# A change to a kernel

A Trainium2 kernel in raw Bass. Each change is traced through the code before it is run; then its result is given, and at the end why.

## The kernel

This version passes the check below. Parts that the changes do not touch are left out, as marked.

~~~python
import numpy as np
import concourse.bass as bass
from concourse import mybir
from contextlib import ExitStack
def attention_and_experts(nc, x, Wq, bq, Wk, bk, Wv, bv, Wo, bo, phase, weights, gate_w, w1, b1, w2, b2, out):
    f32, bf16, i32 = mybir.dt.float32, mybir.dt.bfloat16, mybir.dt.int32
    ALU, ACT, AX = mybir.AluOpType, mybir.ActivationFunctionType, mybir.AxisListType
    ds = bass.ds
    BATCH, SEQ, D = x.shape
    W, H = phase.shape
    HD = D // H
    E, _, DFF = w1.shape
    P = 128
    TOK = BATCH * SEQ
    TILES = TOK // P
    QT = SEQ // P
    SIDES = 2
    SIDE_B = BATCH // SIDES
    SIDE_TILES = TILES // SIDES
    SIDE_TOK = TOK // SIDES
    UNITS = SIDES * H
    BLK = QT * SEQ
    COLS = SIDE_B * BLK
    BANK = 512
# ... lines 25 to 28 left out
    SCALE = 1.0 / np.sqrt(HD)
# ... lines 30 to 32 left out
    PROD = PARTS * PARTS * HD
    MAXROW = 96
    STACK = MAXROW + PARTS
    VC = 32
    OC = HD + 1
    SLOTS = VC // OC
    LEAD = (SLOTS - 1) * OC
    GR = 4
    OTW = (BANK // P) * GR
# ... lines 42 to 50 left out
    TB = BANK // P
    NQ = TOK // BANK
    NQ_SIDE = NQ // SIDES
    CHUNKS = 4
    CH = TILES // CHUNKS
    WH = W // 2
# ... lines 57 to 59 left out
    with ctx:
        def sb(name, shape, dt=f32):
            return ctx.enter_context(nc.sbuf_tensor(name, shape, dt))
        def sem(name):
            return ctx.enter_context(nc.semaphore(name))
        ident = sb("ident", [P, P])
# ... lines 66 to 68 left out
        one_col = sb("one_col", [P, 1])
        order8, ebase = sb("order8", [P, E]), sb("ebase", [P, E])
        token_row = sb("token_row", [P, TILES])
# ... lines 72 to 76 left out
        iw_s = sb("iw_s", [P, W])
        cw = sb("cw", [P, UNITS * W])
        base = sb("base", [P, TILES, D])
        xnT = sb("xnT", [P, TOK])
        heads = xnT
        region = sb("region", [P, TOK])
        xn = region[:, :].rearrange("p (t d) -> p t d", d=D)
        Vall = sb("Vall", [P, UNITS * SIDE_TILES * HD])
# ... lines 85 to 87 left out
        PARTW = PARTS * BANK // 2
# ... lines 89 to 91 left out
        rest = [work[:, 2 * PARTW + i * BANK:2 * PARTW + (i + 1) * BANK] for i in range(2)]
# ... lines 93 to 99 left out
        lg = sb("lg", [P, 6, TILES * E])
        maskb = sb("maskb", [P, TILES * E], bf16)
        r = sb("r", [P, 10, TILES])
        idx_scatter, idx_gather = sb("idx_scatter", [P, TILES], i32), sb("idx_gather", [P, TILES], i32)
        Qs = [sb(f"Qs{i}", [P, SIDE_TOK], bf16) for i in range(2)]
        Ks = [sb(f"Ks{i}", [P, SIDE_TOK], bf16) for i in range(2)]
# ... lines 106 to 118 stand in the diff
        nm_rows = sb("nm_rows", [PARTS * SIDE_TILES, P], bf16)
        flag = sb("flag", [1, 1], i32)
# ... lines 121 to 126 stand in the diff
        small_in, const_ready = sem("small_in"), sem("const_ready")
        SMALL = 8 * 16
        def over(a, n):
            return a.unsqueeze(2).to_broadcast([P, a.shape[1], n])
        def load_stack(sp, u, par, c0=0, n=SIDE_TOK, done=None):
            rows = parts_dram[:, :, :, :, :].rearrange("k s f i c -> k (s f) i c")
            q, k = (rows[kind, ds(u * HD, HD), :, ds(c0, n)] for kind in range(2))
            (d_step, _), (i_step, _), (c_step, _) = k.ap
            to = slice(0, n) if done else slice(c0, c0 + n)
            sp.dma_start(Ks[par][0:PROD, to], bass.AP(k.tensor, k.offset, [[0, PARTS], [i_step, HD * PARTS], [c_step, n]])
                         ).then_inc(done or stack_in[par], 16)
            for i in range(PARTS):
                qi = q[:, i, :]
                sp.dma_start(Qs[par][i * PARTS * HD:(i + 1) * PARTS * HD, to],
                             bass.AP(qi.tensor, qi.offset, [[d_step, HD], [0, PARTS], [c_step, n]])).then_inc(done or stack_in[par], 16)
        def store_parts(sp, m):
            n, kind = m // 2, m % 2
            col = (n % NQ_SIDE) * BANK
            src = part0[m] if n < NQ_SIDE else part[m % 2]
            sp.dma_start(parts_dram[kind, n // NQ_SIDE, :, :, col:col + BANK], src).then_inc(parts_out[m // 4 if n < NQ_SIDE else m % 2], 16)
        def v_to_tiles(n, bank):
            side, ts = n // NQ_SIDE, (n % NQ_SIDE) * TB
            size = H * SIDE_TILES * HD
            dst = Vall[:, side * size:(side + 1) * size].rearrange("p (h t d) -> p t h d", h=H, d=HD)
            return nc.vector.tensor_tensor(dst[:, ts:ts + TB, :, :], bank[:, :].rearrange("p (t h d) -> p t h d", h=H, d=HD),
                                           bv_s[:, :].rearrange("p (h d) -> p h d", d=HD).unsqueeze(1).to_broadcast([P, TB, H, HD]), ALU.add)
        setup = ExitStack()
        with setup:
# ... lines 155 to 161 left out
            phase_s = scratch(W * H)
            ph = scratch(4 * W * H).rearrange("p (a b) -> p a b", a=4)
            stats = scratch(6 * TILES).rearrange("p (t s) -> p t s", s=6)
# ... lines 165 to 181 left out
            with nc.Block() as block:
                @block.sync
                def _(sp):
                    xv = x.rearrange("b (t p) d -> p (b t) d", p=P)
                    for c in range(CHUNKS):
                        sp.dma_start(base[:, c * CH:(c + 1) * CH, :], xv[:, c * CH:(c + 1) * CH, :]).then_inc(x_in[c], 16)
                        if c == 0:
                            for dst, src in ((wq_s, Wq), (wk_s, Wk)):
                                sp.dma_start(dst[:, :], src).then_inc(wqk_in, 16)
                    sp.dma_start(phase_s, phase.rearrange("w h -> (w h)").partition_broadcast(P)).then_inc(small_in, 16)
                    sp.dma_start(brow[:, 0:D], bq.rearrange("(a d) -> a d", a=1)).then_inc(small_in, 16)
                    sp.dma_start(brow[:, D:2 * D], bk.rearrange("(a d) -> a d", a=1)).then_inc(small_in, 16)
                    sp.dma_start(iw_s[:, :], weights.partition_broadcast(P)).then_inc(small_in, 16)
# ... lines 195 to 198 left out
                    for dst, src in ((wv_s, Wv), (wo_s, Wo)):
                        sp.dma_start(dst[:, :], src).then_inc(w_in, 16)
# ... lines 201 to 215 left out
                def _(pool):
                    pool.memset(one_col[:, :], 1.0).then_inc(root_table, 1)
                    pool.memset(zeros, 0.0).then_inc(const_ready, 1)
                    pool.memset(ident[:, :], 0.0).then_inc(pool_const, 1)
# ... lines 220 to 230 left out
                    for i in range(2):
                        pool.memset(Vst_blocks[i][:, :, HD:OC], 1.0).then_inc(pool_const, 1)
# ... lines 233 to 249 left out
                    nc.gpsimd.tensor_tensor(wsq[:, 0:D], wq_s[:, :], wq_s[:, :], ALU.mult).then_inc(w_squared, 1)
                    nc.gpsimd.tensor_tensor(wsq[:, D:2 * D], wk_s[:, :], wk_s[:, :], ALU.mult).then_inc(w_squared, 1)
# ... lines 252 to 269 left out
                def _(act):
                    act.dma_start(bq_s[:, :], bq.rearrange("(d a) -> d a", a=1)).then_inc(bias_in, 16)
                    act.dma_start(bk_s[:, :], bk.rearrange("(d a) -> d a", a=1)).then_inc(bias_in, 16)
                    def root(c, n=1):
                        act.wait_ge(var_ready, c + n)
                        s = slice(c * CH, (c + n) * CH)
                        nc.scalar.activation(ln[:, 1, s], ln[:, 0, s], ACT.Sqrt).then_inc(root_ready, 1)
# ... lines 277 to 279 left out
                    def copy_xT(n):
                        act.wait_ge(xT_made, n + 1)
                        nc.scalar.activation(xnT[:, n * BANK:(n + 1) * BANK], banks[n % 2][:, :], ACT.Copy).then_inc(xT_copied, 1)
# ... lines 283 to 308 left out
                def _(dve):
# ... lines 310 to 319 left out
                    def moments(c):
# ... lines 321 to 324 left out
                        nc.vector.tensor_scalar(ln[:, 0, s], mv[:, s, 1], EPS, None, ALU.add).then_inc(var_ready, 1)
                    def inverse_root(c, n=1):
# ... lines 327 to 330 left out
                        link(nc.vector.scalar_tensor_tensor(ln[:, 4, s], ln[:, 3, s], -0.5, ln[:, 0, s], ALU.mult, ALU.mult))
                        nc.vector.scalar_tensor_tensor(ln[:, 5, s], ln[:, 4, s], 1.5, ln[:, 2, s], ALU.add, ALU.mult).then_inc(rstd_ready, 1)
                    def normalise(c):
                        inverse_root(c)
                        dve.wait_ge(rstd_ready, c + 1)
                        for t in range(c * CH, (c + 1) * CH):
                            nc.vector.tensor_scalar(xn[:, t, :], base[:, t, :], mv[:, t, 0:1], ln[:, 5, t:t + 1],
                                                    ALU.subtract, ALU.mult).then_inc(xn_ready, 1)
# ... lines 339 to 344 left out
                    def rest_of(m):
# ... lines 346 to 348 left out
                        nc.vector.scalar_tensor_tensor(rest[m % 2], banks[2 + m % 4][:, :], (bq_s, bk_s)[m % 2][:, :],
                                                       part0[m][:, 0, :], ALU.add, ALU.subtract).then_inc(rest1, 1)
# ... lines 351 to 367 left out
                    link(nc.vector.scalar_tensor_tensor(bound[:, 2 * D:4 * D], brow, -1.0, brow, ALU.mult, ALU.max))
                    link(nc.vector.tensor_tensor(brow, bound[:, 0:2 * D], bound[:, 2 * D:4 * D], ALU.add))
                    link(nc.vector.reduce_max(one[:, 0:2], brow.rearrange("a (k p) -> a k p", p=D), AX.X))
                    link(nc.vector.tensor_tensor(one[:, 2:3], one[:, 0:1], one[:, 1:2], ALU.mult))
                    link(nc.vector.tensor_scalar(one[:, 3:4], one[:, 2:3], SCALE * HD, S_PLAIN, ALU.mult, ALU.is_lt))
                    link(nc.vector.tensor_copy(flag[:, :], one[:, 3:4]))
                @block.tensor
                def _(pe):
                    def turn_x(n):
# ... lines 377 to 379 left out
                        for i in range(TB):
                            ins = nc.tensor.transpose(banks[n % 2][:, i * P:(i + 1) * P], xn[:, n * TB + i, :], ident[:, :])
# ... lines 382 to 385 left out
                    for n in range(NQ_SIDE):
                        pe.wait_ge(xT_copied, n + 1)
                        for kind, w in enumerate((wq_s, wk_s)):
# ... lines 389 to 391 left out
                            nc.tensor.matmul(banks[2 + m % 4][:, :], w[:, :], xnT[:, n * BANK:(n + 1) * BANK],
# ... lines 393 to 396 left out
                    nc.tensor.matmul(banks[6][0:1, 0:2 * D], one_col[:, :], wsq, start=True, stop=True).then_inc(norms_made, 1)
# ... lines 398 to 405 left out
                    nc.tensor.transpose(banks[0][:, 0:E * FCH], gb_rows[:, 0, :], ident[0:E * FCH, 0:E * FCH])
                    nc.tensor.transpose(banks[0][:, E * FCH:E * FCH + E], gb_rows[0:E, 1, :], ident[0:E, 0:E]).then_inc(gb_turned, 1)
        att = ExitStack()
        with att:
            def asem(name):
                return att.enter_context(nc.semaphore(name))
            rows_in = [asem(f"rows_in{i}") for i in range(2)]
# ... lines 413 to 422 stand in the diff
                "route", "gate_in", "gate_exp", "mask_ready", "index_ready"))
            scattered, pool_comb, base_ready = asem("scattered"), asem("pool_comb"), asem("base_ready")
            gathered = [asem(f"gathered{c}") for c in range(CHUNKS)]
            fc_in = [asem(f"fc_in{i}") for i in range(2)]
            fc_out, stored0 = asem("fc_out"), asem("stored0")
            LOGITS = NQ_SIDE
# ... lines 429 to 433 left out
            def pool_side1(pool):
                for t in range(SIDE_TILES, TILES):
                    nc.gpsimd.tensor_scalar(xn[:, t, :], base[:, t, :], mv[:, t, 0:1], ln[:, 5, t:t + 1],
                                            ALU.subtract, ALU.mult).then_inc(xn1_ready, 1)
            def pe_side1(pe, w):
                if w < W // 2:
# ... lines 440 to 445 left out
                    for q in range(TB):
                        ins = nc.tensor.transpose(x_bank[c % 2][:, q * P:(q + 1) * P], xn[:, (NQ_SIDE + c) * TB + q, :], ident[:, :])
                    ins.then_inc(x_made, 1)
                else:
                    if w == W // 2:
                        pe.wait_ge(x_read, LOGITS)
                    share = TILES // (W // 2)
# ... lines 453 to 456 left out
            def dve_side1(dve, w):
                if w < W // 2 and w % 2 == 0:
# ... lines 459 to 461 left out
                    nc.vector.tensor_copy(xnT[:, n * BANK:(n + 1) * BANK], x_bank[c % 2][:, :]).then_inc(x_read, 1)
            def pe_qkv(pe, par, w):
                c4, phase_ = w // (W // 4), w % 4
                if phase_ == 0:
# ... lines 466 to 469 left out
                    nc.tensor.matmul(x_bank[i % 2][:, :], (wq_s, wk_s)[j % 2][:, :], xnT[:, n * BANK:(n + 1) * BANK],
# ... lines 471 to 479 left out
            def dve_qkv(dve, par, w):
# ... lines 481 to 484 left out
                if phase_ == 0:
                    dve.wait_ge(x_made, i + 1)
                    dve.wait_ge(parts_out[j % 2], 16 * (NQ_SIDE + j // 2))
                    nc.vector.tensor_scalar(p_[:, 0, :], x_bank[i % 2][:, :], (bq_s, bk_s)[j % 2][:, :], None, ALU.add).then_inc(part_step, 1)
                    dve.wait_ge(part_step, 2 * j + 1)
                    nc.vector.scalar_tensor_tensor(r_, x_bank[i % 2][:, :], (bq_s, bk_s)[j % 2][:, :], p_[:, 0, :],
                                                   ALU.add, ALU.subtract).then_inc(x_read, 1)
# ... lines 492 to 507 left out
            def pe_routing(pe, w):
                if w == 6:
                    pe.wait_ge(mask_ready, 1)
                    pe.wait_ge(x_read, C0)
                    for i, before in enumerate((below_b, ones_b)):
                        nc.tensor.matmul(x_bank[i][:, 0:TILES * E], before[:, :], maskb[:, :], start=True, stop=True).then_inc(x_made, 1)
            def dve_routing(dve, w):
# ... lines 515 to 521 left out
                if w == 0:
                    dve.wait_ge(x_made, C0)
                    nc.vector.tensor_copy(lg[:, 5, :], x_bank[LOGITS % 2][:, 0:TILES * E]).then_inc(x_read, 1)
                if w == 4:
                    dve.wait_ge(x_read, C0)
                    link(nc.vector.reduce_max(r[:, 0, :], g[5], AX.X))
                    nc.vector.tensor_tensor(g[0], g[5], over(r[:, 0, :], E), ALU.subtract).then_inc(gate_in, 1)
# ... lines 529 to 534 left out
                if w == 6:
# ... lines 536 to 539 left out
                    nc.vector.tensor_copy(lg[:, 0, E:TILES * E], x_bank[1][:, 0:(TILES - 1) * E]).then_inc(x_read, 2)
# ... lines 541 to 561 left out
                if w == 15:
# ... lines 563 to 565 left out
                    nc.vector.tensor_tensor(r[:, 0, :], r[:, 3, :], r[:, 6, :], ALU.mult).then_inc(index_ready, 1)
            links = {4: 2, 5: 2, 6: 2, 7: 2, 8: 2, 9: 2, 10: 2, 11: 2, 12: 3, 13: 4, 14: 5, 15: 1}
            ROUTED = [sum(links.get(v, 0) for v in range(w)) for w in range(W)]
            def act_gate(act):
                act.wait_ge(gate_in, 1)
                nc.scalar.activation(lg[:, 1, :], lg[:, 0, :], ACT.Exp).then_inc(gate_exp, 1)
            HALF_CH = CH // 2
            def pool_scatter(pool, c, after=None):
                if c == 0:
                    pool.wait_ge(index_ready, 3)
                for t in range(c * HALF_CH, (c + 1) * HALF_CH):
                    if after is not None:
                        pool.wait_ge(exp_done, after + 2 * (t % HALF_CH))
                    pool.indirect_dma_start(out=slots_dram, out_offset=bass.IndirectOffsetOnAxis(
                        ap=idx_scatter[:, t:t + 1], axis=0), in_=xn[:, t, :], in_offset=None).then_inc(scattered, 16)
            def sp_expert_in(sp, e, par):
                sp.dma_start(e_x[par], slots_dram[ds(e * CAP, CAP), :].rearrange("(t p) d -> p t d", p=P)).then_inc(fc_in[par], 16)
                w1_rows = w1.rearrange("e d f -> (e d) f")
                w2_rows = w2.rearrange("e f d -> (e f) d")
                sp.dma_start(e_w1[par], w1_rows[ds(e * D, D), :]).then_inc(fc_in[par], 16)
                sp.dma_start(e_w2[par], w2_rows[ds(e * DFF, DFF), :].rearrange("(f p) d -> p f d", p=P)).then_inc(fc_in[par], 16)
                sp.dma_start(e_b2[par][:, :], b2.rearrange("e d -> (e d)")[ds(e * D, D)].partition_broadcast(P)).then_inc(fc_in[par], 16)
            def sp_expert_out(sp, e):
                sp.wait_ge(x_read, (e + 1) * EI + X0)
                sp.dma_start(expert_dram[ds(e * CAP, CAP), :].rearrange("(t p) d -> p t d", p=P), e_o).then_inc(fc_out, 16)
            def pe_expert(pe, e, pair_e, par, w):
# ... lines 592 to 600 left out
                elif w < 2 + 2 * FCH:
                    f, half = (w - 2) // 2, (w - 2) % 2
# ... lines 603 to 613 left out
            def dve_expert(dve, e, par, w):
# ... lines 615 to 621 left out
                elif w < 2 + 2 * FCH:
                    f, half = (w - 2) // 2, (w - 2) % 2
# ... lines 624 to 632 left out
            def pool_gather(pool, c, after=None):
                if c == 0:
                    pool.wait_ge(fc_out, 16 * (E + 1))
                for t in range(c * HALF_CH, (c + 1) * HALF_CH):
                    if after is not None:
                        pool.wait_ge(exp_done, after + 2 * (t % HALF_CH))
# ... lines 639 to 641 left out
            def pool_combine(pool, c):
                s = slice(c * CH, (c + 1) * CH)
                nc.gpsimd.tensor_tensor(base[:, s, :], base[:, s, :], bo_s[:, :].unsqueeze(1).to_broadcast([P, CH, D]),
                                        ALU.add).then_inc(pool_comb, 1)
                pool.wait_ge(gathered[c], 16 * CH)
                nc.gpsimd.tensor_tensor(got[:, s, :], got[:, s, :], over(r[:, 0, s], D), ALU.mult).then_inc(pool_comb, 1)
                pool.wait_ge(pool_comb, 2 * (c + 1))
                nc.gpsimd.tensor_tensor(base[:, s, :], base[:, s, :], got[:, s, :], ALU.add).then_inc(base_ready, 1)
            hv = heads[:, :].rearrange("p (t f) -> p t f", f=D)
            hT0 = region[:, 0:BANK]
            OUT_STEPS = W // 2
            def pe_output(pe, n, w):
                i = XO + 2 * n
                if w == 0:
                    pe.wait_ge(x_read, i)
                    for q in range(TB):
                        ins = nc.tensor.transpose(x_bank[0][:, q * P:(q + 1) * P], hv[:, n * TB + q, :], ident[:, :])
# ... lines 659 to 664 left out
            def dve_output(dve, n, w):
# ... lines 666 to 670 left out
                if w == 2:
                    dve.wait_ge(x_made, i + 2)
                    b = base[:, n * TB:(n + 1) * TB, :]
                    nc.vector.tensor_tensor(b, b, x_bank[1][:, :].rearrange("p (t d) -> p t d", d=D), ALU.add).then_inc(x_read, 1)
# ... lines 675 to 680 left out
            def load_rows(sp, u, par):
                sp.wait_ge(nm_copied, u + 2)
                for i in range(PARTS):
                    sp.dma_start(Qs[par][MAXROW + i:MAXROW + i + 1, :].rearrange("a (t c) -> a t c", c=P),
                                 nm_rows[i * SIDE_TILES:(i + 1) * SIDE_TILES, :]).then_inc(rows_in[par], 16)
# ... lines 686 to 692 left out
            def pe_scores(pe, no, par, p, rr):
                pe.wait_ge(sc_read, no + p + 1)
                for qt in range(QT):
                    ins = nc.tensor.matmul(sc_bank[rr][:, qt * SEQ:(qt + 1) * SEQ], Qs[par][0:PROD, ds(p * SEQ + qt * P, P)],
                                           Ks[par][0:PROD, ds(p * SEQ, SEQ)], start=True, stop=True)
                ins.then_inc(sc_made, 1)
            def dve_scores(dve, no, par, p, rr):
                dve.wait_ge(sc_made, no + p + 1)
                nc.vector.reduce_max(negmax[par][:, ds(p * QT, QT)], sc_bank[rr][:, :].rearrange("p (t k) -> p t k", k=SEQ),
# ... lines 702 to 705 left out
            def transposed_products(par, p, rr):
                for kt in range(QT):
                    ins = nc.tensor.matmul(sc_bank[rr][:, kt * SEQ:(kt + 1) * SEQ], Ks[par][0:STACK, ds(p * SEQ + kt * P, P)],
                                           Qs[par][0:STACK, ds(p * SEQ, SEQ)], start=True, stop=True)
                ins.then_inc(sc_made, 1)
            def dve_transposed(dve, no, par, p, rr):
                dve.wait_ge(sc_made, no + p + 1)
                nc.vector.tensor_copy(T[par][:, ds(p * BANK, BANK)], sc_bank[rr][:, :]).then_inc(sc_read, 1)
            def dve_split(dve, no, u, par):
                n = SIDE_TILES
                dve.wait_ge(sc_read, no + SIDE_B + 2)
                dve.wait_ge(nm_turned, u + 1)
                nc.vector.tensor_copy(nm_parts[:, 0:n], negmax[par][:, :]).then_inc(split, 1)
                dve.wait_ge(split, 4 * u + 1)
                nc.vector.tensor_tensor(nm_rest[:, :], negmax[par][:, :], nm_parts[:, 0:n], ALU.subtract).then_inc(split, 1)
                dve.wait_ge(split, 4 * u + 2)
# ... lines 722 to 728 stand in the diff
            def dve_turn_max(dve, pair, par):
                u = 2 * pair + par
                if not (isinstance(pair, int) and u == 0):
                    dve.wait_ge(rows_in[1 - par], ROWS * (pair + par))
                dve.wait_ge(nm_turned, u + 2)
                nc.vector.tensor_copy(nm_rows[:, :], bank_b[0:PARTS * SIDE_TILES, 0:P]).then_inc(nm_copied, 1)
            def pe_products(pe, u, par, w, rr):
                q = GROUP_OF[w]
                slot, bank = w - FIRST_OF[q], pv_bank[q % 2]
                opens, closes = slot == 0, w == LAST_OF[q]
                pe.wait_ge(v_staged, u + 1)
                pe.wait_ge(exp_done, u * W + w + 1)
                if opens:
                    pe.wait_ge(pv_copied, u * GROUPS + q + 1)
                for half in range(2):
                    for kt in range(QT):
                        for j in range(GR):
                            blk = (2 * j + half) * QT + kt
                            at = LEAD + blk * VC - slot * OC
                            ins = nc.tensor.matmul(bank[VC * j:VC * (j + 1), half * SEQ:(half + 1) * SEQ], Vst[par][:, at:at + VC],
                                                   Pr[rr][:, blk * SEQ:(blk + 1) * SEQ], start=opens and half == 0 and kt == 0,
                                                   stop=closes and half == 1 and kt == QT - 1)
                ins.then_inc(pv_done, 1)
            def dve_products(dve, u, q):
                dve.wait_ge(pv_done, u * W + LAST_OF[q] + 1 + 2)
                dve.wait_ge(turned, u * GROUPS + q + 1)
# ... lines 755 to 806 stand in the diff
            FIRST_OF = (0, 3, 6, 8, 11, 14)
            LAST_OF = (2, 5, 7, 10, 13, 15)
# ... lines 809 to 819 stand in the diff
                for phase, w0, w1_ in (PHASES0 if first else PHASES):
                    for w in range(w0, w1_):
                        step(phase, w, w - w0, w % 2)
                        if w == WH:
                            after(None)
                    after(phase)
            FIRST, SECOND, PLAIN, EXPERT, FINAL = range(5)
            KINDS = ([FIRST, SECOND] + [PLAIN] * (EPAIR - 2) + [EXPERT] * (E // 2)
                     + [PLAIN] * (LAST - EPAIR - E // 2) + [FINAL])
            def units(unit):
                for pair, kind in enumerate(KINDS):
                    for par in range(2):
                        unit(pair, par, kind)
            def plain_tensor(pe):
                pe.sem_inc(pv_done, 2)
                pe.sem_inc(turned, 2)
                pe.sem_inc(nm_turned, 1)
                for u in range(2):
                    pe.wait_ge(stack_in[u], LOADS * (2 - u))
                    for p in range(SIDE_B):
                        if u == 1 and p == EARLY:
                            pe.wait_ge(rows_in[0], ROWS)
                            for q in range(SIDE_B):
                                if q % 2 == 0 and q:
                                    pe.wait_ge(t0_copied, q // 2)
                                else:
                                    pe.wait_ge(sc_read, T0_NO + q // 2 + q % 2 + 1)
                                transposed_products(0, q, q % 2)
                        pe_scores(pe, 2 * SIDE_B if u and p >= EARLY else SIDE_B * u, u, p, p % 2)
                    pe_turn_max(pe, u)
                def unit(pair, par, kind):
                    u = 2 * pair + par
                    two, one = kind != FINAL, kind != FINAL or par == 0
# ... lines 853 to 858 stand in the diff
                                pe_scores(pe, pair_no(u, 0), par, k * A_PAIRS + c, c % 2)
                        if phase == B and one:
                            pe.wait_ge(rows_in[1 - par], ROWS * (pair + 1 + par))
                            pe_transposed(pe, pair_no(u, 1, two), 1 - par, k, rr)
                        if kind == FIRST:
                            (pe_side1, pe_routing)[par](pe, w)
                        elif kind == SECOND:
                            pe_qkv(pe, par, w)
                        elif kind == EXPERT:
                            pe_expert(pe, u - EU, pair - EPAIR, par, w)
                        elif kind == FINAL:
# ... lines 870 to 884 stand in the diff
                        if u == 1 and p == EARLY:
                            for q in range(1, SIDE_B, 2):
                                dve_transposed(dve, T0_NO, 0, q, q % 2)
                            dve.wait_ge(t0_copied, SIDE_B // 2)
                            dve.sem_inc(sc_read, SIDE_B // 2)
                        dve_scores(dve, 2 * SIDE_B if u and p >= EARLY else SIDE_B * u, u, p, p % 2)
                    dve_split(dve, 2 * SIDE_B * u, u, u)
                    dve_turn_max(dve, 0, u)
                def unit(pair, par, kind):
                    u = 2 * pair + par
                    two, one = kind != FINAL, kind != FINAL or par == 0
                    first = kind == FIRST and par == 0
# ... lines 897 to 902 stand in the diff
                        if phase == B and one:
                            dve.wait_ge(exp_done, W * u + 1)
                            dve_transposed(dve, pair_no(u, 1, two), 1 - par, k, rr)
                        if kind == FIRST:
                            (dve_side1, dve_routing)[par](dve, w)
                        elif kind == SECOND:
                            dve_qkv(dve, par, w)
                        elif kind == EXPERT:
                            dve_expert(dve, u - EU, par, w)
                        elif kind == FINAL:
# ... lines 913 to 934 stand in the diff
                def unit(pair, par, kind):
                    u = 2 * pair + par
                    if kind == FIRST and par == 0:
                        act.wait_ge(sc_read, T0_NO + SIDE_B + 2)
                    elif kind == FINAL and par == 1:
                        act.wait_ge(sc_read, pair_no(u, 0) - SIDE_B + 2)
                    for half in range(2):
                        if half == 0:
                            if kind == FIRST and par == 1:
                                act.wait_ge(sc_read, pair_no(0, 1) + SIDE_B + 2)
                            elif kind != FIRST and not (kind == FINAL and par == 1):
                                act.wait_ge(sc_read, pair_no(u, 0) + 2)
                        for w in range(half * WH, (half + 1) * WH):
                            act_step(act, u * W + w, par, w % 2)
                        if kind == FIRST and par == 1 and half == 0:
# ... lines 950 to 964 stand in the diff
                            pool_scatter(pool, c, paced)
                        c = 2 * (u - CU) + half
                        if 0 <= c < 2 * CHUNKS:
                            pool_gather(pool, c, paced)
# ... lines 969 to 985 stand in the diff
                    load_rows(sp, u, u)
                def unit(u, par, e=None, next_expert=False):
                    sp.wait_ge(sc_made, pair_no(u, 0))
                    load_stack(sp, u + 2, par)
                    if e is not None:
                        sp_expert_out(sp, e)
                    if next_expert:
                        sp_expert_in(sp, e + 2, 1 - par)
                    load_rows(sp, u + 2, par)
# ... lines 995 to 1007 left out
                for u in range(4, EU):
                    unit(u, u % 2)
                sp.wait_ge(scattered, 16 * TILES)
# ... lines 1011 to 1015 left out
                for e in range(E):
                    unit(EU + 1 + e, (e + 1) % 2, e, next_expert=e + 2 < E)
                for u in range(EU + E + 1, 2 * LAST):
                    unit(u, u % 2)
                sp_output(sp)
                for i in range(2):
                    sp.wait_ge(rows_in[i], ROWS * UNITS // 2)
                    sp.wait_ge(stack_in[i], LOADS * (UNITS // 2 + 1 - i))
# ... lines 1024 to 1028 left out
            g_in, g_start, g_scores, g_angle, g_sine, g_exp, g_sum, g_chain, g_turned, g_copied, g_out, g_done = (asem(n) for n in (
# ... lines 1030 to 1032 left out
            def general_tiles(eng, tile):
                with eng.Fori(0, UNITS) as u:
                    with eng.Fori(0, SIDE_B) as b:
                        tile(u, b, (u * SIDE_B + b) * QT)
            def general_sync(sp):
# ... lines 1038 to 1043 left out
                sp.wait_ge(g_in, LOADS * UNITS * SIDE_B)
            def general_tensor(pe):
                pe.sem_inc(g_scores, QT)
                def tile(u, b, n0):
                    for qt in range(QT):
# ... lines 1049 to 1054 left out
                        for kt in range(QT):
                            ins = nc.tensor.transpose(banks[1][:, kt * P:(kt + 1) * P], g_acc[:, kt * P:(kt + 1) * P], ident[:, :])
                        ins.then_inc(g_turned, 1)
                        pe.wait_ge(g_copied, n + 1)
                        for kt in range(QT):
                            ins = nc.tensor.matmul(banks[2][:, 0:HD], g_accT[:, kt * P:(kt + 1) * P],
                                                   Vall[:, ds(u * SIDE_TILES * HD + (b * QT + kt) * HD, HD)], start=kt == 0, stop=kt == QT - 1)
                        ins.then_inc(g_out, 1)
                general_tiles(pe, tile)
            def general_scalar(act):
                def tile(u, b, n0):
                    for qt in range(QT):
                        with act.Fori(0, W) as w:
# ... lines 1068 to 1071 left out
                            nc.scalar.activation(g_p, g_y, ACT.Exp, bias=g_col[:, 0:1], accum_out=g_col[:, 1:2]).then_inc(g_exp, 1)
                general_tiles(act, tile)
            def general_vector(dve):
                dve.sem_inc(g_done, 1)
                def tile(u, b, n0):
                    for qt in range(QT):
# ... lines 1078 to 1081 left out
                        with dve.Fori(0, W) as w:
# ... lines 1083 to 1103 left out
                            nc.vector.scalar_tensor_tensor(g_acc, g_p, g_col[:, 3:4], g_acc, ALU.mult, ALU.add).then_inc(g_sum, 1)
# ... lines 1105 to 1108 left out
                        first = u * HD + (u // H) * (SIDE_TILES - 1) * D + (b * QT + qt) * D
                        nc.vector.tensor_copy(heads[:, ds(first, HD)], banks[2][:, 0:HD]).then_inc(g_done, 1)
# ... lines 1111 to 1121 left out
            def all_general_sync(sp):
                sp_side1(sp, 0, PARTS1)
                sp.wait_ge(scattered, 16 * TILES)
# ... lines 1125 to 1131 left out
            def all_general_tensor(pe):
# ... lines 1133 to 1144 left out
                pe.wait_ge(g_done, UNITS * SIDE_B * QT + 1)
# ... lines 1146 to 1167 left out
            def all_general_gpsimd(pool):
                pool.sem_inc(fc_out, 16)
# ... lines 1170 to 1193 left out
        with fin:
# ... lines 1195 to 1202 left out
            with nc.Block() as block:
# ... lines 1204 to 1232 left out
                def _(dve):
                    for n in range(N):
                        dve.wait_ge(o_made, n + 1)
                        b = base[:, T0 + n * TB:T0 + (n + 1) * TB, :]
                        nc.vector.tensor_tensor(b, b, banks[2 + n % 2][:, :].rearrange("p (t d) -> p t d", d=D), ALU.add).then_inc(o_added, 1)
# ... lines 1238 to 1263 left out
~~~

## The check

Each version is built for the chip and then run in the instruction-level simulator with its race detector on. The run must end, and the outputs must be finite and agree with the reference within bounds. A version can fail by a data race, a semaphore race, a deadlock, NaN or inf, wrong values, a read of memory that it has not written, or a refusal by the build. The simulator fills memory that was never written with NaN and refuses most reads of bytes that still belong to an earlier tile. The race detector takes semaphore waits and drains, with what follows from them, as order. Queue order serves between TensorE's matmuls and transposes, except in the row-tile case below; on another engine it does not order a compute instruction's write after an earlier compute instruction's read, whatever the distance. It also counts as data races, when nothing orders them, two engines on one PSUM bank and 32-partition quadrant, reads included; two matmuls from different row tiles of one tiling mode into one bank and quadrant; and two Pool instructions in which different Q7 cores both read or both write the same 16 partitions, the cores being counted from each operand's start partition. A wait on an engine's compute instruction covers its earlier compute instructions. Most reads of SBUF or PSUM bytes last written under another tensor's name are refused, padding included.

## Change 1, to the kernel above

~~~diff
--- before.py
+++ after.py
@@ -106,13 +106,11 @@
         Vst = [sb(f"Vst{i}", [P, LEAD + SIDE_TILES * VC]) for i in range(2)]
         Vst_blocks = [v[:, LEAD:LEAD + SIDE_TILES * VC].rearrange("p (t c) -> p t c", c=VC) for v in Vst]
         pv_s = [sb(f"pv_s{i}", [P, BANK]) for i in range(2)]
-        OT = [sb(f"OT{i}", [P, WH * OTW * OC]) for i in range(2)]
-        rsum = [sb(f"rsum{i}", [P, WH * OTW]) for i in range(2)]
-        gain = sb("gain", [P, WH * OTW])
-        terms = sb("terms", [P, WH + 1, OTW * HD])
-        flat_terms = terms[:, :, :].rearrange("p w a -> p (w a)")
-        mv = flat_terms[:, 0:2 * TILES].rearrange("p (t s) -> p t s", s=2)
-        ln = flat_terms[:, 2 * TILES:8 * TILES].rearrange("p (a t) -> p a t", a=6)
+        rsum = sb("rsum", [P, SLOTS, OTW])
+        gain = sb("gain", [P, SLOTS, OTW])
+        terms = [sb(f"terms{i}", [P, SLOTS, OTW * HD]) for i in range(2)]
+        mv = sb("mv", [P, TILES, 2])
+        ln = sb("ln", [P, 6, TILES])
         negmax = [sb(f"negmax{i}", [P, SIDE_TILES]) for i in range(2)]
         nm_rest = sb("nm_rest", [P, SIDE_TILES])
         nm_parts = sb("nm_parts", [P, P], bf16)
@@ -121,6 +119,7 @@
         banks = [ctx.enter_context(nc.psum_tensor(f"bank{i}", [P, BANK], f32)) for i in range(7)]
         bank_b = ctx.enter_context(nc.psum_tensor("bank_b", [P, 2 * BANK], bf16))
         pv_bank, tr_bank, sc_bank, x_bank = banks[0:2], banks[2], banks[3:5], banks[5:7]
+        sum_bank = bank_b[:, BANK:BANK + 2 * OTW * HD].bitcast(f32)
         stack_in = [sem(f"stack_in{i}") for i in range(2)]
         LOADS = (1 + PARTS) * 16
         parts_out = [sem(f"parts_out{i}") for i in range(2)]
@@ -413,10 +412,11 @@
             ROWS = PARTS * 16
             sc_made, sc_read = asem("sc_made"), asem("sc_read")
             split, nm_turned, nm_copied = asem("split"), asem("nm_turned"), asem("nm_copied")
-            v_staged, exp_done, pv_done, pv_copied, turned, turned_copied = (asem(n) for n in (
-                "v_staged", "exp_done", "pv_done", "pv_copied", "turned", "turned_copied"))
-            rsum_ready, half_read, summed, pool_step = asem("rsum_ready"), asem("half_read"), asem("summed"), asem("pool_step")
-            last_half, exp_table, t0_copied = asem("last_half"), asem("exp_table"), asem("t0_copied")
+            v_staged, exp_done, pv_done, pv_copied, turned = (asem(n) for n in (
+                "v_staged", "exp_done", "pv_done", "pv_copied", "turned"))
+            inverted, gain_ready, terms_ready, terms_summed, summed = (asem(n) for n in (
+                "inverted", "gain_ready", "terms_ready", "terms_summed", "summed"))
+            exp_table, t0_copied = asem("exp_table"), asem("t0_copied")
             x_made, x_read = asem("x_made"), asem("x_read")
             xn1_ready, part_step, side_parts = asem("xn1_ready"), asem("part_step"), asem("side_parts")
             route, gate_in, gate_exp, mask_ready, index_ready = (asem(n) for n in (
@@ -722,7 +722,9 @@
                 nc.vector.tensor_copy(nm_parts[:, n:2 * n], nm_rest[:, :]).then_inc(split, 1)
                 dve.wait_ge(split, 4 * u + 3)
                 nc.vector.tensor_tensor(nm_parts[:, 2 * n:3 * n], nm_rest[:, :], nm_parts[:, n:2 * n], ALU.subtract).then_inc(split, 1)
-            def pe_turn_max(pe, u):
+            def pe_turn_max(pe, u, heads_before=0):
+                if heads_before:
+                    pe.wait_ge(summed, heads_before)
                 pe.wait_ge(split, 4 * u + 4)
                 pe.wait_ge(nm_copied, u + 1)
                 nc.tensor.transpose(bank_b[:, 0:P], nm_parts[:, :], identb[:, :]).then_inc(nm_turned, 1)
@@ -755,52 +757,43 @@
                 nc.vector.tensor_copy(pv_s[q % 2][:, :], pv_bank[q % 2][:, :]).then_inc(pv_copied, 1)
             def pe_turn(pe, u, q):
                 pe.wait_ge(pv_copied, u * GROUPS + q + 1 + 2)
-                pe.wait_ge(turned_copied, u * GROUPS + q + 1)
+                if u or q:
+                    pe.wait_ge(terms_ready, u * GROUPS + q)
                 for i in range(BANK // P):
                     ins = nc.tensor.transpose(tr_bank[:, i * P:(i + 1) * P], pv_s[q % 2][:, i * P:(i + 1) * P], ident[:, :])
                 ins.then_inc(turned, 1)
             def dve_turned(dve, u, q):
-                half, size = FIRST_OF[q] // WH, LAST_OF[q] - FIRST_OF[q] + 1
-                dve.wait_ge(half_read, 2 * u + half + 1)
-                dve.wait_ge(turned, u * GROUPS + q + 1 + 2)
-                w = FIRST_OF[q] - half * WH
-                dst = OT[half][:, w * OTW * OC:(w + size) * OTW * OC].rearrange("p (s a c) -> p a s c", s=size, c=OC)
-                src = tr_bank[:, :].rearrange("p (a c) -> p a c", c=VC)[:, :, 0:size * OC].rearrange("p a (s c) -> p a s c", c=OC)
-                nc.vector.tensor_copy(dst, src).then_inc(turned_copied, 1)
-            def dve_row_sums(dve, u, half):
-                dve.wait_ge(turned_copied, GROUPS * u + GROUPS // 2 * (half + 1) + 1)
-                row_sums = OT[half][:, :].rearrange("p (a c) -> p a c", c=OC)[:, :, HD:OC]
-                nc.vector.reciprocal(rsum[half][:, :].rearrange("p (a b) -> p a b", b=1), row_sums).then_inc(rsum_ready, 1)
+                n, size = u * GROUPS + q, LAST_OF[q] - FIRST_OF[q] + 1
+                slots = tr_bank[:, :].rearrange("p (a c) -> p a c", c=VC)[:, :, 0:size * OC].rearrange("p a (s c) -> p s a c", c=OC)
+                weight = over(iw_s[:, FIRST_OF[q]:LAST_OF[q] + 1], OTW)
+                dve.wait_ge(turned, n + 1 + 2)
+                nc.vector.reciprocal(rsum[:, 0:size, :].unsqueeze(3), slots[:, :, :, HD:OC]).then_inc(inverted, 1)
+                dve.wait_ge(inverted, n + 1)
+                nc.vector.tensor_tensor(gain[:, 0:size, :], rsum[:, 0:size, :], weight, ALU.mult).then_inc(gain_ready, 1)
+                dve.wait_ge(gain_ready, n + 1)
+                if n >= 2:
+                    dve.wait_ge(terms_summed, n - 1)
+                nc.vector.tensor_tensor(terms[n % 2][:, 0:size, :].rearrange("p s (a d) -> p s a d", d=HD), slots[:, :, :, 0:HD],
+                                        gain[:, 0:size, :].unsqueeze(3).to_broadcast([P, size, OTW, HD]), ALU.mult).then_inc(terms_ready, 1)
+            def pe_sum(pe, u, q):
+                n = u * GROUPS + q
+                pe.wait_ge(terms_ready, n + 1)
+                if q == 0:
+                    pe.wait_ge(nm_copied, min(u + 2 if u else 1, UNITS - 1) + 2)
+                    if u:
+                        pe.wait_ge(summed, u)
+                for w in range(FIRST_OF[q], LAST_OF[q] + 1):
+                    ins = nc.tensor.matmul(sum_bank, ident[:, :], terms[n % 2][:, w - FIRST_OF[q], :], start=w == 0, stop=w == W - 1)
+                ins.then_inc(terms_summed, 1)
+            def dve_heads(dve, u):
+                dve.wait_ge(terms_summed, (u + 1) * GROUPS)
+                at = u * HD + (u // H) * (SIDE_TILES - 1) * D
+                dst = heads[:, ds(at, (SIDE_TILES - 1) * D + HD)]
+                dst = bass.AP(dst.tensor, dst.offset, [dst.ap[0], [D, BANK // P], [GR * D, GR], [1, HD]])
+                nc.vector.tensor_copy(dst, sum_bank.rearrange("p (q j d) -> p q j d", j=GR, d=HD)).then_inc(summed, 1)
             def act_step(act, g, par, rr):
                 act.wait_ge(pv_done, g + 1)
                 nc.scalar.activation(Pr[rr][:, :], T[par][:, :], ACT.Exp, scale=cw[:, ds(g, 1)]).then_inc(exp_done, 1)
-            def sum_half(eng, ops, step, first, u, half):
-                a = WH * OTW
-                eng.wait_ge(rsum_ready, 2 * u + half + 1)
-                ops.tensor_tensor(gain[:, :].rearrange("p (w a) -> p w a", a=OTW), rsum[half][:, :].rearrange("p (w a) -> p w a", a=OTW),
-                                  over(iw_s[:, half * WH:(half + 1) * WH], OTW), ALU.mult).then_inc(step, 1)
-                eng.wait_ge(step, first + 1)
-                o = OT[half][:, :].rearrange("p (a c) -> p a c", c=OC)[:, :, 0:HD]
-                ops.tensor_tensor(terms[:, 0:WH, :].rearrange("p w (a d) -> p (w a) d", d=HD), o, over(gain[:, :], HD),
-                                  ALU.mult).then_inc(half_read, 1)
-                eng.wait_ge(half_read, 2 * u + half + 3)
-                n, k = WH // 2, 1
-                while n > 1:
-                    ops.tensor_tensor(terms[:, 0:n, :], terms[:, 0:n, :], terms[:, n:2 * n, :], ALU.add).then_inc(step, 1)
-                    n, k = n // 2, k + 1
-                    eng.wait_ge(step, first + k)
-                if half == 0:
-                    ops.tensor_tensor(terms[:, WH, :], terms[:, 0, :], terms[:, 1, :], ALU.add).then_inc(step, 1)
-                    return k + 1
-                ops.tensor_tensor(terms[:, 0, :], terms[:, 0, :], terms[:, 1, :], ALU.add).then_inc(step, 1)
-                eng.wait_ge(step, first + k + 1)
-                at = u * HD + (u // H) * (SIDE_TILES - 1) * D
-                dst = heads[:, ds(at, (SIDE_TILES - 1) * D + HD)]
-                dst = bass.AP(dst.tensor, dst.offset, [dst.ap[0], [D, BANK // P], [GR * D, GR], [1, HD]])
-                x_, y_ = (terms[:, i, :].rearrange("p (q j d) -> p q j d", j=GR, d=HD) for i in (0, WH))
-                ops.tensor_tensor(dst, x_, y_, ALU.add).then_inc(summed, 1)
-                return k + 1
-            HALF_STEPS = WH.bit_length()
             def stage_v(pool, u, par):
                 nc.gpsimd.tensor_copy(Vst_blocks[par][:, :, 0:HD], Vall[:, ds(u * SIDE_TILES * HD, SIDE_TILES * HD)]
                                       .rearrange("p (t d) -> p t d", d=HD)).then_inc(v_staged, 1)
@@ -809,11 +802,13 @@
             GROUPS = len(FIRST_OF)
             GROUP_OF = tuple(sum(w > last for last in LAST_OF) for w in range(W))
             TURN_AT = {min(last + 1, W - 1): q for q, last in enumerate(LAST_OF)}
+            SUM_AT = {last + 2: q for q, last in enumerate(LAST_OF) if last + 2 < W}
             A, B, C, D_ = range(4)
             PHASES = ((A, 0, W // 4), (B, W // 4, 3 * W // 4), (C, 3 * W // 4, W))
             PHASES0 = ((D_, 0, 2), (B, 2, 2 + SIDE_B), (A, 2 + SIDE_B, W - 2), (C, W - 2, W))
             A_PAIRS = SIDE_B // (W // 4)
             LAST = UNITS // 2 - 1
+            MAX_AT = 4
             EPAIR = 4
             EU = 2 * EPAIR
             def run_steps(step, after, first):
@@ -853,6 +848,10 @@
                     first = kind == FIRST and par == 0
                     def step(phase, w, k, rr):
                         pe_products(pe, u, par, w, rr)
+                        if w == 0 and u:
+                            pe_sum(pe, u - 1, GROUPS - 1)
+                        if w == 1 and u == 1:
+                            pe_turn_max(pe, 2, 1)
                         if phase == A and two:
                             pe.wait_ge(stack_in[par], LOADS * (pair + 3 - par))
                             for c in range(A_PAIRS):
@@ -870,15 +869,16 @@
                             pe_output(pe, 2 * par + w // OUT_STEPS, w % OUT_STEPS)
                         if w in TURN_AT:
                             pe_turn(pe, u, TURN_AT[w])
-                    def after(phase):
-                        if phase == (C if first else B) and two:
-                            pe_turn_max(pe, u + 2)
-                    run_steps(step, after, first)
+                        if w == MAX_AT and two and not first:
+                            pe_turn_max(pe, u + 2, u)
+                        if w in SUM_AT:
+                            pe_sum(pe, u, SUM_AT[w])
+                    run_steps(step, lambda phase: None, first)
                 units(unit)
+                pe_sum(pe, UNITS - 1, GROUPS - 1)
             def plain_vector(dve):
                 dve.sem_inc(sc_read, 2)
                 dve.sem_inc(pv_copied, 2)
-                dve.sem_inc(turned_copied, 1)
                 dve.sem_inc(nm_copied, 1)
                 for u in range(2):
                     for p in range(SIDE_B):
@@ -897,6 +897,10 @@
                     def step(phase, w, k, rr):
                         if w in TURN_AT:
                             dve_products(dve, u, TURN_AT[w])
+                        if w == 1 and u:
+                            dve_heads(dve, u - 1)
+                        if w == 2 and u == 1:
+                            dve_turn_max(dve, 1, 0)
                         if phase == A and two:
                             for c in range(A_PAIRS):
                                 dve_scores(dve, pair_no(u, 0), par, k * A_PAIRS + c, c % 2)
@@ -913,22 +917,17 @@
                             dve_output(dve, 2 * par + w // OUT_STEPS, w % OUT_STEPS)
                         if w in TURN_AT:
                             dve_turned(dve, u, TURN_AT[w])
+                        if w == MAX_AT and two and not first:
+                            dve_turn_max(dve, pair + 1, par)
                     def after(phase):
                         if phase == A and two:
                             dve_split(dve, pair_no(u, 0), u + 2, par)
-                        if phase is None:
-                            dve_row_sums(dve, u, 0)
-                        if phase == (C if first else B) and two:
-                            dve_turn_max(dve, pair + 1, par)
-                        if phase == C:
-                            dve_row_sums(dve, u, 1)
                     run_steps(step, after, first)
                 units(unit)
-                dve.wait_ge(pool_step, HALF_STEPS * (2 * UNITS - 1))
-                sum_half(dve, nc.vector, last_half, 0, UNITS - 1, 1)
+                dve_heads(dve, UNITS - 1)
                 dve.wait_ge(summed, UNITS)
             def plain_scalar(act):
-                nc.scalar.activation(gain[:, 0:1], one_col[:, :], ACT.Exp).then_inc(exp_table, 1)
+                nc.scalar.activation(gain[:, 0, 0:1], one_col[:, :], ACT.Exp).then_inc(exp_table, 1)
                 for q in range(0, SIDE_B, 2):
                     act.wait_ge(sc_made, T0_NO + q + 1)
                     nc.scalar.activation(T[0][:, q * BANK:(q + 1) * BANK], sc_bank[0][:, :], ACT.Copy).then_inc(t0_copied, 1)
@@ -950,15 +949,13 @@
                             act_gate(act)
                 units(unit)
             def plain_gpsimd(pool):
-                pool.sem_inc(half_read, 2)
                 pool.wait_ge(exp_table, 1)
                 pool.wait_ge(xn1_ready, SIDE_TILES)
                 pool.sem_inc(fc_out, 16)
                 for u in range(2):
                     stage_v(pool, u, u)
-                def unit(u, par, last=False):
-                    for half in range(1 if last else 2):
-                        sum_half(pool, nc.gpsimd, pool_step, HALF_STEPS * (2 * u + half), u, half)
+                def unit(u):
+                    for half in range(2):
                         paced = u * W + WH * half + 10
                         c = 2 * u + half - 3
                         if 0 <= c < 2 * CHUNKS:
@@ -969,17 +966,13 @@
                             if c % 2:
                                 pool_combine(pool, c // 2)
                 CU = EU + E + 1
-                for u in range(H):
-                    unit(u, u % 2)
+                for u in range(2 * LAST):
+                    unit(u)
                     stage_next(pool, u)
-                for u in range(H, 2 * LAST):
-                    unit(u, u % 2)
-                    stage_v(pool, u + 2, u % 2)
-                unit(UNITS - 2, 0)
-                unit(UNITS - 1, 1, last=True)
             def stage_next(pool, u):
                 if u == H - 2:
                     pool.wait_ge(x_read, X0)
+                pool.wait_ge(pv_done, (u + 1) * W + 2)
                 stage_v(pool, u + 2, u % 2)
             def plain_sync(sp):
                 for u in range(2):
~~~

### Trace

1. Hunks, in order.
- Buffers: `OT` is dropped. `rsum` and `gain` become `[P, SLOTS, OTW]`, `terms` becomes two tiles, and `mv` and `ln` get their own tensors.
- PSUM: `sum_bank`, an f32 view of the upper part of `bank_b`.
- Semaphores: `turned_copied`, `rsum_ready`, `half_read`, `pool_step`, `last_half` go; `inverted`, `gain_ready`, `terms_ready`, `terms_summed` come.
- `pe_turn_max` gains a wait on `summed`.
- `dve_turned` scales straight out of `tr_bank`; `pe_sum` adds by identity matmul; `dve_heads` evacuates; `sum_half` goes.
- `SUM_AT` and `MAX_AT` are added.
- PE and DVE loops: the max turn moves to w = 4, or to unit 1 for unit 2's maxima.
- ACT's table warm-up writes `gain[:, 0, 0:1]`.
- Pool: no sums; `stage_next` waits on `pv_done`.

2. Shapes. OTW = 4·4 = 16. The groups have sizes 3, 3, 2, 3, 3, 2, so SLOTS is 3, which fits HD = 8, OC = 9. `terms` then has 3·128 f32 per tile. `sum_bank` takes bf16 columns 512 to 767, bytes 1024 to 1535 of a 2 KiB bank, and its view is 128 f32 wide. The matmul is f32 by f32, 128 by 128, within one bank. SBUF shrinks: two `OT` tiles of 4608 bytes go, while the new tensors are small. The space question closes.

3. Operands. `slots` has p, s, a, c: three free dims. Reciprocal and multiply each take one PSUM input, with `gain` in SBUF, and the outputs are f32 in SBUF. Vector may read PSUM once per instruction, so these are legal.

4. Are `rsum`, `gain` and `terms` safe on reuse? Reads after writes are guarded by `inverted` n+1, `gain_ready` n+1 and, on PE, `terms_ready` n+1. The reciprocal of group n overwrites `rsum` read at n−1. It waits `turned` n+3; with 2 preset, that is PE's turn n, which itself waited `terms_ready` n, hence group n−1's multiply, and that multiply had waited `gain_ready`. The same chain covers `gain` and the overwrite of `tr_bank`. `terms[n % 2]` waits `terms_summed` n−1, the sum of group n−2. For n = 0 and 1 nothing precedes. Every reuse has a wait behind it.

5. Does that last wait ever run ahead of PE's program? TURN_AT is {3:0, 6:1, 8:2, 11:3, 14:4, 15:5}; SUM_AT is {4:0, 7:1, 9:2, 12:3, 15:4}, and group 5 is summed at w = 0 of the next unit. Group 2 at w = 8 needs sum 0 (w = 4); group 5 at w = 15 needs sum 3 (w = 12); the next group 0 at w = 3 needs sum 4 (w = 15 before); the next group 1 at w = 6 needs sum 5 (w = 0). At w = 15 PE turns group 5 after its products and only then sums group 4, which is ready from w = 14. No cycle.

6. Does a max transpose break an open sum? The Trainium skill's PSUM page says that a transpose of 2-byte elements clears the bank's written-bits, so a transpose into `bank_b` between two accumulating matmuls would lose partial sums. The group of unit u opens at w = 4 (`start=w == 0`) and closes at w = 0 of unit u+1. For u ≥ 1, `pe_turn_max(pe, u + 2, u)` stands before `SUM_AT` in the same step and waits `summed` ≥ u, which is after the evacuation of unit u−1. Unit 0 skips it (`not first`); unit 1 makes it at w = 1, after sum 5 of unit 0 at w = 0, waiting `summed` 1. No group is open at any transpose.

7. Bank conflicts in `bank_b`. DVE copies maxima v and takes `nm_copied` to v+2 with 1 preset. `pe_sum` with q = 0 waits 3 at u = 0 (v = 1 copied), u+4 afterwards (v = u+2), and 33 at u = 30 and 31 (v = 31). It also waits `summed` u. `pe_turn_max` waits `nm_copied` u+1, the copy of the previous one. DVE's readers wait `nm_turned` or `terms_summed`. PE and DVE never meet there.

8. Deadlock around unit 1 on PE and DVE. PE w = 0: products, sum 5, stack wait, scores. DVE w = 1: `dve_heads(0)`, then PE w = 1 transposes maxima 2 (split 12 came after phase A of unit 0). DVE w = 2 copies, `nm_copied` 4. After w = 3, `dve_split` for 3 wants `nm_turned` 4: preset 1 plus three turns. At w = 4 maxima 3 follow; PE's phase B wants `rows_in[0]` at 2·ROWS, the rows of unit 2. In order between these two engines.

9. What of the sync engine? `unit` issues `load_stack(sp, u + 2, par)` and then `load_rows(sp, u + 2, par)`, which waits `nm_copied` u+4. PE at unit 1, w = 0 waits `stack_in[1]` at 2·LOADS, the stack of unit 3. If that stack were queued behind `load_rows` of unit 2, SP would wait for `nm_copied` 4, which needs PE w = 1, behind PE's own stack wait: a cycle. The calls for u = 0 to 3 lie in lines 995 to 1007, left out. That stack needs only unit 0's phase B finished, so an order that avoids the cycle exists; the printed lines do not decide it. It stays an open risk.

10. Steady units: at unit 2, stack 4 stands behind rows of 3, copied at unit 1, w = 4. The last max turn is at u = 29. This is fine.

11. Pool. `stage_next` for u waits `pv_done` (u+1)·16+2, with 2 preset, so all products of unit u have read `Vst[u % 2]`. It runs to u = 29, staging 31. Removing the sums leaves scatter and gather with their waits on `index_ready`, `fc_out` and `exp_done`; no remaining printed wait names a removed semaphore.

12. `heads` aliases `xnT`. Units below H write side 0, whose Q, K and V projections ended in the setup block; the first of these writes, `dve_heads(0)`, waits `terms_summed` 6, which PE raises in unit 1, after all its steps of unit 0. Units 16 and up write side 1, long after the PE reads, which DVE followed through `x_made`. `pe_output` reads side 0 late; PE has by then waited `summed` in each `pe_sum` with q = 0. The tail is `pe_sum(31, 5)`, `dve_heads(31)`, `summed` 32. The values match: weight over row sum, times product, summed over 16 w.

13. ACT's warm-up write of `gain` precedes DVE's through `exp_done`, `pv_done` and `turned`. `mv` and `ln` are written in the setup block under their own names.

14. Weighing: the riskiest new access is the running sum in `bank_b` beside the max transposes, closed by `pe.wait_ge(summed, heads_before)` and the `nm_copied` wait in `pe_sum`. Nothing printed is a certain fault. The only serious alternative is a hang at unit 1 through the hidden SP order of step 9. The forecast is a pass, with a deadlock as runner-up.

Verdict before the run: it passes the check (chance of passing: 62 in 100).

### Result

The version passed the check. It also gave the right result on a Trainium2 chip.

## Why change 1 passed

A near version failed with a data race:

~~~text
PsumBankConflict: PSUM bank conflict (core 0): PE WRITE(bank_b) and the earlier DVE READ(bank_b) both use PSUM bank 7, partitions 0-31, and nothing orders them: the earlier instruction is DVE instruction #204 and engine PE is only synchronized with DVE instructions through #200.
Prior Instruction I-16636 : DVE TensorCopy wait:S[terms_summed]>=6 out=[dt.float32@xnT_set:[[4096, 128], [128, 4], [512, 4], [1, 8]]] in=[dt.float32@bank_b_set+256:[[512, 128], [1, 128]]]  update:S[summed]++1
[cut]
~~~

From that version to this one:

~~~diff
--- before.py
+++ after.py
@@ -723,5 +723,7 @@
                 dve.wait_ge(split, 4 * u + 3)
                 nc.vector.tensor_tensor(nm_parts[:, 2 * n:3 * n], nm_rest[:, :], nm_parts[:, n:2 * n], ALU.subtract).then_inc(split, 1)
-            def pe_turn_max(pe, u):
+            def pe_turn_max(pe, u, heads_before=0):
+                if heads_before:
+                    pe.wait_ge(summed, heads_before)
                 pe.wait_ge(split, 4 * u + 4)
                 pe.wait_ge(nm_copied, u + 1)
@@ -777,6 +779,8 @@
                 n = u * GROUPS + q
                 pe.wait_ge(terms_ready, n + 1)
-                if q == 0 and u:
-                    pe.wait_ge(summed, u)
+                if q == 0:
+                    pe.wait_ge(nm_copied, min(u + 2 if u else 1, UNITS - 1) + 2)
+                    if u:
+                        pe.wait_ge(summed, u)
                 for w in range(FIRST_OF[q], LAST_OF[q] + 1):
                     ins = nc.tensor.matmul(sum_bank, ident[:, :], terms[n % 2][:, w - FIRST_OF[q], :], start=w == 0, stop=w == W - 1)
@@ -848,5 +852,5 @@
                             pe_sum(pe, u - 1, GROUPS - 1)
                         if w == 1 and u == 1:
-                            pe_turn_max(pe, 2)
+                            pe_turn_max(pe, 2, 1)
                         if phase == A and two:
                             pe.wait_ge(stack_in[par], LOADS * (pair + 3 - par))
@@ -867,5 +871,5 @@
                             pe_turn(pe, u, TURN_AT[w])
                         if w == MAX_AT and two and not first:
-                            pe_turn_max(pe, u + 2)
+                            pe_turn_max(pe, u + 2, u)
                         if w in SUM_AT:
                             pe_sum(pe, u, SUM_AT[w])
~~~

The weak place is `bank_b`, which now holds both the bf16 max transposes and the f32 running sum. The rule is in the check and the message: PE and DVE may not touch one PSUM bank and quadrant unordered, reads included. The PSUM page gives such collisions as a real hazard on the chip.

`dve_heads` for unit 0 waits `terms_summed` 6 and reads the bank. In the near version `pe_turn_max(pe, 2)` at unit 1, w = 1 waited only for `split` 12 and `nm_copied` 3, both older than that read. The message names the copy with `terms_summed>=6`, then a PE write ordered through DVE #200 but not #204. By the printed lines the writer is that transpose: from unit 1 on, a sum's opening matmul already waited `summed`, and each transpose at `MAX_AT` waits for a `split` that DVE makes after the read. The added `pe.wait_ge(summed, heads_before)`, passed 1 here and u at `MAX_AT`, orders it.

The reverse pair, the DVE copy of maxima against the opening matmul of a sum, is ordered by `pe.wait_ge(nm_copied, min(u + 2 if u else 1, UNITS - 1) + 2)`. No run shows that edit alone. What keeps a transpose, which clears the bank's written-bits, out of an open sum is the order of PE's own program, which the near version already had.

The trace in hindsight. Steps 6 and 7 decided it: they name the two waits by which the passing version differs from the near one. Recounted, maxima v bring `nm_copied` to v+2 with 1 preset, so the opening sum waits 3 at u = 0, u+4 up to u = 29, and 33 for the last two; the transpose at unit 1 waits `summed` 1.

Step 9 rested on left-out lines: the order of the sync engine's first units and `pair_no`. The pass settles that no cycle arises there, though the printed code does not show it. Unit sizes such as HD = 8 were not printed with the kernel; the message's access pattern `[128, 4], [512, 4], [1, 8]` agrees with them.

To carry over. When an accumulator is placed in a PSUM bank that already serves transposes, check in both directions that each TensorE write waits for the other use's last DVE read, and that no transpose falls inside an open accumulation.
